# A change to a kernel

A Trainium2 kernel in Tile for eight cores. Each change is traced through the code before it is run; then its result is given, and at the end why.

## The reference

~~~python
import numpy as np
import jax
import jax.numpy as jnp
def _softmax(x, axis=-1):
    return jax.nn.softmax(x, axis=axis)
def _gelu(x):
    return jax.nn.gelu(x, approximate=True)
def _silu(x):
    return jax.nn.silu(x)
def _sigmoid(x):
    return jax.nn.sigmoid(x)
def _layernorm(x, axis=-1, eps=1e-05):
    m = jnp.mean(x, axis=axis, keepdims=True)
    v = jnp.var(x, axis=axis, keepdims=True)
    return (x - m) / jnp.sqrt(v + eps)
def _scatter_add(tgt, idx, src, axis=0):
    return tgt.at[idx].add(src)
def _segment_sum(src, seg, n):
    return jax.ops.segment_sum(src, seg, n)
kernel_name = 'mk_adaln_d1_jaxref_r8_0b6c38'
def setup_float32(seed: int=0):
    np.random.seed(seed)
    _w = jnp.asarray
    def _L0_attn_setup():
        import jax, jax.numpy as jnp
        import numpy as np
        import math
        D_MODEL = 256
        N_HEADS = 16
        D_HEAD = 128
        BATCH = 2
        SEQ = 256
        key = jax.random.key(0)
        ks = jax.random.split(key, 5)
        std = 0.02
        x = jax.random.normal(ks[0], (BATCH, SEQ, D_MODEL), dtype=jnp.float32)
        W_Q = std * jax.random.normal(ks[1], (N_HEADS, D_HEAD, D_MODEL), dtype=jnp.float32)
        W_K = std * jax.random.normal(ks[2], (N_HEADS, D_HEAD, D_MODEL), dtype=jnp.float32)
        W_V = std * jax.random.normal(ks[3], (N_HEADS, D_HEAD, D_MODEL), dtype=jnp.float32)
        W_O = std * jax.random.normal(ks[4], (N_HEADS, D_MODEL, D_HEAD), dtype=jnp.float32)
        return {'x': x, 'W_Q': W_Q, 'W_K': W_K, 'W_V': W_V, 'W_O': W_O}
    _L0_attn_in = _L0_attn_setup()
    def _L0_ffn_setup():
        import jax, jax.numpy as jnp
        import numpy as np
        B, S, D = (4, 256, 256)
        E = 8
        N_SHARE = 2
        N_ROUTED = E - N_SHARE
        H = 1024 // E
        key = jax.random.key(0)
        ks = jax.random.split(key, 12)
        s = 0.02
        return {'x': jax.random.normal(ks[0], (B, S, D), jnp.float32), 'Wg': jax.random.normal(ks[1], (D, E), jnp.float32) * s, 'bg': jnp.zeros((E,), jnp.float32), 'Wgate': jax.random.normal(ks[2], (N_ROUTED, D, H), jnp.float32) * s, 'bgate': jnp.zeros((N_ROUTED, H), jnp.float32), 'Wup': jax.random.normal(ks[3], (N_ROUTED, D, H), jnp.float32) * s, 'bup': jnp.zeros((N_ROUTED, H), jnp.float32), 'Wdown': jax.random.normal(ks[4], (N_ROUTED, H, D), jnp.float32) * s, 'bdown': jnp.zeros((N_ROUTED, D), jnp.float32), 'Ws_up': jax.random.normal(ks[5], (D, N_SHARE * H), jnp.float32) * s, 'bs_up': jnp.zeros((N_SHARE * H,), jnp.float32), 'Ws_down': jax.random.normal(ks[6], (N_SHARE * H, D), jnp.float32) * s, 'bs_down': jnp.zeros((D,), jnp.float32)}
    _L0_ffn_in = _L0_ffn_setup()
    _L0_c = _w((lambda *s: np.random.randn(*s).astype(np.float32) * 0.05)(8, 256))
    _L0_wmod = _w((lambda *s: np.random.randn(*s).astype(np.float32) * 0.05)(256, 6 * 256) * 256 ** (-0.5))
    _d = {'L0_attn_x': _L0_attn_in['x'], 'L0_attn_W_Q': _L0_attn_in['W_Q'], 'L0_attn_W_K': _L0_attn_in['W_K'], 'L0_attn_W_V': _L0_attn_in['W_V'], 'L0_attn_W_O': _L0_attn_in['W_O'], 'L0_ffn_Wg': _L0_ffn_in['Wg'], 'L0_ffn_bg': _L0_ffn_in['bg'], 'L0_ffn_Wgate': _L0_ffn_in['Wgate'], 'L0_ffn_bgate': _L0_ffn_in['bgate'], 'L0_ffn_Wup': _L0_ffn_in['Wup'], 'L0_ffn_bup': _L0_ffn_in['bup'], 'L0_ffn_Wdown': _L0_ffn_in['Wdown'], 'L0_ffn_bdown': _L0_ffn_in['bdown'], 'L0_ffn_Ws_up': _L0_ffn_in['Ws_up'], 'L0_ffn_bs_up': _L0_ffn_in['bs_up'], 'L0_ffn_Ws_down': _L0_ffn_in['Ws_down'], 'L0_ffn_bs_down': _L0_ffn_in['bs_down'], 'L0_c': _L0_c, 'L0_wmod': _L0_wmod}
    _x0 = _d['L0_attn_x']
    _d['L0_attn_x'] = jax.random.normal(jax.random.fold_in(jax.random.key(0), 1), (8, 512, 256), dtype=_x0.dtype)
    del _x0
    return _d
def reference_float32(L0_attn_x, L0_attn_W_Q, L0_attn_W_K, L0_attn_W_V, L0_attn_W_O, L0_ffn_Wg, L0_ffn_bg, L0_ffn_Wgate, L0_ffn_bgate, L0_ffn_Wup, L0_ffn_bup, L0_ffn_Wdown, L0_ffn_bdown, L0_ffn_Ws_up, L0_ffn_bs_up, L0_ffn_Ws_down, L0_ffn_bs_down, L0_c, L0_wmod):
    def _L0_attn_ref(x, W_Q, W_K, W_V, W_O):
        import jax, jax.numpy as jnp
        import numpy as np
        import math
        D_MODEL = 256
        N_HEADS = 16
        D_HEAD = 128
        BATCH = 2
        SEQ = 256
        d_head = W_Q.shape[1]
        seq_len = x.shape[1]
        scale = 1.0 / math.sqrt(d_head)
        q = jnp.einsum('bsd,hed->bhse', x, W_Q)
        k = jnp.einsum('bsd,hed->bhse', x, W_K)
        v = jnp.einsum('bsd,hed->bhse', x, W_V)
        scores = jnp.einsum('bhse,bhme->bhsm', q, k) * scale
        causal = jnp.triu(jnp.ones((seq_len, seq_len), dtype=bool), k=1)
        scores = jnp.where(causal, jnp.float32(-1000000000.0), scores)
        pattern = jax.nn.softmax(scores, axis=-1)
        z = jnp.einsum('bhsm,bhme->bhse', pattern, v)
        out = jnp.einsum('bhse,hde->bsd', z, W_O)
        return out
    def _L0_ffn_ref(x, Wg, bg, Wgate, bgate, Wup, bup, Wdown, bdown, Ws_up, bs_up, Ws_down, bs_down):
        import jax, jax.numpy as jnp
        import numpy as np
        B, S, D = (4, 256, 256)
        E = 8
        N_SHARE = 2
        N_ROUTED = E - N_SHARE
        H = 1024 // E
        b, s, d = x.shape
        T = b * s
        n = Wgate.shape[0]
        xf = x.reshape(T, d)
        gate = xf @ Wg + bg
        vals, ids = jax.lax.top_k(gate, n)
        rows = jnp.arange(T)[:, None]
        masked = jnp.full_like(gate, -jnp.inf).at[rows, ids].set(vals)
        probs = jax.nn.softmax(masked, axis=-1)
        routed_mask = (ids[:, :, None] == jnp.arange(n)).any(axis=1)
        w = probs[:, :n] * routed_mask
        g = jnp.einsum('td,ndh->tnh', xf, Wgate) + bgate
        u = jnp.einsum('td,ndh->tnh', xf, Wup) + bup
        h = jax.nn.silu(g) * u
        eo = jnp.einsum('tnh,nhd->tnd', h, Wdown) + bdown
        routed_out = jnp.einsum('tnd,tn->td', eo, w)
        share = jax.nn.silu(xf @ Ws_up + bs_up) @ Ws_down + bs_down
        return (routed_out + share).reshape(b, s, d)
    x = L0_attn_x
    mod = (_silu(L0_c) @ L0_wmod).reshape(L0_c.shape[0], 6, 1, -1)
    sa, ca, ga, sb, cb, gb = (mod[:, 0], mod[:, 1], mod[:, 2], mod[:, 3], mod[:, 4], mod[:, 5])
    ga = (2 * (ga >= 0) - 1) * jnp.maximum(jnp.abs(ga), 0.25)
    gb = (2 * (gb >= 0) - 1) * jnp.maximum(jnp.abs(gb), 0.25)
    h = _layernorm(x, axis=-1) * (1 + ca) + sa
    x = x + ga * _L0_attn_ref(h, L0_attn_W_Q, L0_attn_W_K, L0_attn_W_V, L0_attn_W_O)
    h = _layernorm(x, axis=-1) * (1 + cb) + sb
    x = x + gb * _L0_ffn_ref(h, L0_ffn_Wg, L0_ffn_bg, L0_ffn_Wgate, L0_ffn_bgate, L0_ffn_Wup, L0_ffn_bup, L0_ffn_Wdown, L0_ffn_bdown, L0_ffn_Ws_up, L0_ffn_bs_up, L0_ffn_Ws_down, L0_ffn_bs_down)
    return x
_drawn_inputs = setup_float32
def setup_float32(seed=0):
    import zlib
    import numpy as np
    out = dict(_drawn_inputs(seed))
    spreads = {'L0_ffn_bg': (0.0, 0.8),
     'L0_ffn_bgate': (0.0, 0.8),
     'L0_ffn_bup': (0.0, 0.8),
     'L0_ffn_bdown': (0.0, 0.8),
     'L0_ffn_bs_up': (0.0, 0.8),
     'L0_ffn_bs_down': (0.0, 1.076)}
    factors = {'L0_attn_W_Q': 8.0,
     'L0_attn_W_K': 8.0,
     'L0_attn_W_V': 6.8,
     'L0_attn_W_O': 6.717,
     'L0_ffn_Wg': 8.0,
     'L0_ffn_Wgate': 8.0,
     'L0_ffn_Wup': 8.0,
     'L0_ffn_Wdown': 8.0,
     'L0_ffn_Ws_up': 4.298,
     'L0_ffn_Ws_down': 4.051}
    for name, (base, spread) in spreads.items():
        noise = np.random.default_rng([zlib.crc32(name.encode()), seed]).standard_normal(out[name].shape)
        drawn = base * np.exp(spread * noise) if base else spread * noise
        out[name] = jnp.asarray(drawn.astype(out[name].dtype))
    for name, factor in factors.items():
        out[name] = (out[name] * factor).astype(out[name].dtype)
    return out
def setup_inputs():
    return {k: jnp.asarray(v).astype(jnp.bfloat16) for k, v in setup_float32(0).items()}
def reference(**inputs):
    out = reference_float32(**{k: v.astype(jnp.float32) for k, v in inputs.items()})
    return jax.tree.map(lambda v: v.astype(jnp.bfloat16), out)
~~~

## The kernel

This version passes the check below.

~~~python
import math
import concourse.bass as bass
import concourse.tile as tile
from concourse import mybir
from concourse.libnrt import ArmIdentity, get_dma_mask_from_physical
F32 = mybir.dt.float32
BF = mybir.dt.bfloat16
ACT = mybir.ActivationFunctionType
ALU = mybir.AluOpType
AX = mybir.AxisListType
POOL = mybir.EngineType.Pool
NH, DH, D, S = 16, 128, 256, 512
NT = 4
TS = ((0, 1, 2), (3,))
NE, H = 6, 128
SCALE = 1.0 / math.sqrt(DH)
EPS = 1e-5
def input_shard_spec():
    b = ("core_a", "core_b", "hbm")
    return {"L0_attn_x": (b, None, None), "L0_c": (b, None)}
def kernel(tc: tile.TileContext, ins: dict, outs: list) -> None:
    nc = tc.nc
    out = outs[0]
    x = ins["L0_attn_x"]
    with (
        tc.sbuf_pool(name="const", bufs=1) as cst,
        tc.sbuf_pool(name="work", bufs=3) as wk,
        tc.psum_pool(name="ps", bufs=8) as ps,
    ):
        xs = cst.tile([128, NT, D], BF, name="xs")
        rows = cst.tile([14, 128], BF, name="rows")
        wmod = cst.tile([128, 2, 6 * D], BF, name="wmod")
        WT = cst.tile([128, 3, 2, NH, 128], BF, name="WT")
        WoT = cst.tile([128, NH, D], BF, name="WoT")
        wg = cst.tile([128, 2, 8], BF, name="wg")
        bg = cst.tile([128, 8], BF, name="bg")
        wga = cst.tile([128, 2, NE, H], BF, name="wga")
        wup = cst.tile([128, 2, NE, H], BF, name="wup")
        wsu = cst.tile([128, 2, 2 * H], BF, name="wsu")
        wdn = cst.tile([128, NE + 2, D], BF, name="wdn")
        bdn = cst.tile([128, D], BF, name="bdn")
        xr = x[0].rearrange("(t p) d -> p t d", p=128)
        cT = cst.tile([128, 2], BF, name="cT")
        nc.sync.dma_start(out=xs[:, 0:2, :], in_=xr[:, 0:2, :])
        nc.scalar.dma_start(out=xs[:, 2:4, :], in_=xr[:, 2:4, :])
        nc.sync.dma_start(out=cT[:], in_=ins["L0_c"][0].rearrange("(k p) -> p k", p=128))
        wmr = ins["L0_wmod"].rearrange("(k p) n -> p k n", p=128)
        def load_t(name, a, b):
            w = ins["L0_attn_" + name][a:b].rearrange("h r c -> (h r) c")
            if name == "W_O":
                dst = WoT[:, a:b, :].rearrange("p h d -> p (h d)")[:, None, :]
            else:
                dst = WT[:, ("W_Q", "W_K", "W_V").index(name), :, a:b, :].rearrange("p k h e -> p k (h e)")
            nc.sync.dma_start_transpose(out=dst, in_=w)
        nc.sync.dma_start(out=wmod[:, :, 0:2 * D], in_=wmr[:, :, 0:2 * D])
        for a, b in ((0, 2), (2, 4)):
            for name in ("W_Q", "W_K", "W_V"):
                load_t(name, a, b)
        nc.sync.dma_start(out=wmod[:, :, 2 * D:], in_=wmr[:, :, 2 * D:])
        for a, b in ((4, 8), (8, 16)):
            for name in ("W_Q", "W_K", "W_V"):
                load_t(name, a, b)
        load_t("W_O", 0, 8)
        def load_ffn(i):
            if i == 0:
                nc.sync.dma_start(out=rows[0:6, :], in_=ins["L0_ffn_bgate"][:, :])
                nc.sync.dma_start(out=rows[6:12, :], in_=ins["L0_ffn_bup"][:, :])
                nc.sync.dma_start(out=rows[12:14, :], in_=ins["L0_ffn_bs_up"][:].rearrange("(a b) -> a b", a=2))
                nc.sync.dma_start(out=bdn[0:6, :], in_=ins["L0_ffn_bdown"][:, :])
                nc.sync.dma_start(out=bdn[6:7, :], in_=ins["L0_ffn_bs_down"][None, :])
            elif i == 1:
                nc.sync.dma_start(out=wdn[:, 0:NE], in_=ins["L0_ffn_Wdown"].rearrange("n p d -> p n d"))
                nc.sync.dma_start(out=wdn[:, NE:], in_=ins["L0_ffn_Ws_down"].rearrange("(n p) d -> p n d", p=128))
            elif i == 2:
                nc.sync.dma_start(out=wg[:], in_=ins["L0_ffn_Wg"].rearrange("(k p) n -> p k n", p=128))
                nc.sync.dma_start(out=bg[0:1, :], in_=ins["L0_ffn_bg"][None, :])
                nc.sync.dma_start(out=wsu[:], in_=ins["L0_ffn_Ws_up"].rearrange("(k p) n -> p k n", p=128))
            else:
                k = i - 3
                for w, name in ((wga, "L0_ffn_Wgate"), (wup, "L0_ffn_Wup")):
                    nc.sync.dma_start(out=w[:, k], in_=ins[name].rearrange("n (k p) h -> k p n h", p=128)[k])
        ident = cst.tile([128, 128], BF, name="ident")
        nc.gpsimd.memset(ident[:], 1.0)
        nc.gpsimd.affine_select(ident[:], ident[:], [[1, 128]], ALU.is_equal, 0.0, base=0, channel_multiplier=-1)
        mhalf = cst.tile([128, NT], F32, name="mhalf")
        nc.gpsimd.memset(mhalf[:], -0.5)
        nc.gpsimd.memset(bdn[:], 0.0)
        nc.gpsimd.memset(bg[:], 0.0)
        ones = cst.tile([128, 128], BF, name="ones")
        nc.vector.memset(ones[:], 1.0)
        shift = cst.tile([128, 1], F32, name="shift")
        nc.vector.memset(shift[:], -18.0)
        V = cst.tile([128, NT, NH, 130], BF, name="V")
        sel = cst.tile([128, NE, 128], BF, name="sel")
        def ln_stats(src, tiles, name, side=lambda i: None):
            n = len(tiles)
            st = wk.tile([128, n, 6], F32, name="st" + name, tag="st")
            mv = wk.tile([128, n, 2], F32, name="mv" + name, tag="mv")
            rs = wk.tile([128, n], F32, name="rs" + name, tag="rs")
            for i, t in enumerate(tiles):
                nc.vector.bn_stats(st[:, i, :], src[:, t, :])
                side(i)
            for i in range(n):
                nc.vector.bn_aggr(mv[:, i, :], st[:, i, :])
            side(n)
            nc.vector.tensor_scalar(rs[:], mv[:, :, 1], EPS, None, ALU.add)
            nc.gpsimd.tensor_tensor(rs[:], rs[:], mhalf[:, 0:n], ALU.pow)
            return mv, rs
        def ln_apply(src, tiles, dst_bf, stats):
            mv, rs = stats
            for i, t in enumerate(tiles):
                nc.vector.tensor_scalar(dst_bf[:, i, :], src[:, t, :], mv[:, i, 0:1], rs[:, i:i + 1],
                                        ALU.subtract, ALU.mult)
        sc_e = cst.tile([128, 2], F32, name="sc_e")
        sc_r = cst.tile([128, 2], F32, name="sc_r")
        sc_f = cst.tile([128, 2], F32, name="sc_f")
        scT = cst.tile([128, 2, 3], BF, name="scT")
        mod = cst.tile([128, 12], F32, name="mod")
        diag = cst.tile([128, 4, 128], BF, name="diag")
        gab = [cst.tile([128, D], BF, name=f"gab{i}") for i in range(2)]
        gb = gab[1]
        rt = cst.tile([128, 14], F32, name="rt")
        def silu_c(i):
            if i == 0:
                nc.vector.tensor_scalar(sc_e[:], sc_e[:], 1.0, None, ALU.add)
            elif i == 1:
                nc.vector.reciprocal(sc_r[:], sc_e[:])
            elif i == 2:
                nc.vector.tensor_tensor(scT[:, :, 0], cT[:], sc_r[:], ALU.mult)
        def mod_h():
            m_ps = ps.tile([128, 4], F32, name="m_psh", tag="b")
            for j in range(4):
                for k in range(2):
                    nc.tensor.matmul(m_ps[:, j:j + 1], wmod[:, k, j * 128:(j + 1) * 128], scT[:, k, 0:1],
                                     start=(k == 0), stop=(k == 1 and j < 2))
                if j >= 2:
                    nc.tensor.matmul(m_ps[:, j:j + 1], ones[0:1, :], ones[0:1, 0:1], start=False, stop=True)
            nc.vector.tensor_copy(mod[:, 0:4], m_ps[:])
        def silu_split():
            nc.vector.tensor_tensor(sc_f[:], cT[:], sc_r[:], ALU.mult)
            for i in range(3):
                if i:
                    nc.vector.tensor_copy(scT[:, :, i], sc_f[:])
                if i < 2:
                    nc.vector.tensor_tensor(sc_f[:], sc_f[:], scT[:, :, i], ALU.subtract)
        def mod_rest():
            m_ps = ps.tile([128, 8, 3], F32, name="m_psr", tag="b")
            for j in range(4, 12):
                for k in range(2):
                    c = (j if j < 6 else j + 4 if j < 8 else j - 2) * 128
                    w = wmod[:, k, c:c + 128]
                    nc.tensor.matmul(m_ps[:, j - 4, :], w, scT[:, k, :], start=(k == 0), stop=(k == 1))
            nc.vector.tensor_reduce(mod[:, 4:12], m_ps[:], AX.X, ALU.add)
            sg = cst.tile([128, 4], F32, name="gsign")
            m = mod[:, 4:8]
            nc.vector.tensor_scalar(sg[:], m, 0.0, 2.0, ALU.is_ge, ALU.mult)
            nc.vector.tensor_scalar(sg[:], sg[:], -1.0, None, ALU.add)
            nc.vector.tensor_tensor(m, m, sg[:], ALU.mult)
            nc.vector.tensor_scalar(m, m, 0.25, None, ALU.max)
            nc.vector.tensor_tensor(m, m, sg[:], ALU.mult)
            for k in range(4):
                nc.vector.tensor_scalar(diag[:, k, :], ident[:], mod[:, 4 + k:5 + k], None, ALU.mult)
            nc.vector.tensor_scalar(mod[:, 10:12], mod[:, 10:12], 1.0, None, ALU.add)
        def gate_row(i):
            g_ps = ps.tile([128, D], F32, name=f"g_ps{i}", tag="b")
            nc.tensor.matmul(g_ps[:], ones[:], diag[:, 2 * i:2 * i + 2, :].rearrange("p a b -> p (a b)"),
                             start=True, stop=True)
            nc.vector.tensor_copy(gab[i][:], g_ps[:])
        def bias_cols():
            rt_ps = ps.tile([128, 14], BF, name="rt_ps", tag="b")
            nc.tensor.transpose(rt_ps[:], rows[:], ident[0:14, 0:14])
            nc.vector.tensor_copy(rt[:], rt_ps[:])
        hn = cst.tile([128, NT, D], BF, name="hn")
        hT = cst.tile([128, 2, S], BF, name="hT")
        wdg = wdn
        bdg = bdn
        tp1 = {}
        def LN1_t(hf):
            for k in range(2):
                tp = tp1[(hf, k)] = ps.tile([128, 256], BF, name=f"tp{k}{hf}", tag="b")
                for i in range(2):
                    nc.tensor.transpose(tp[:, i * 128:(i + 1) * 128], hn[:, hf * 2 + i, k * 128:(k + 1) * 128],
                                        ident[:])
        def LN1_e(hf):
            c = slice(hf * 256, hf * 256 + 256)
            nc.scalar.activation(hT[:, 0, c], tp1[(hf, 0)][:], ACT.Identity, bias=mod[:, 0:1], scale=mod[:, 2:3])
            nc.vector.tensor_scalar(hT[:, 1, c], tp1[(hf, 1)][:], mod[:, 3:4], mod[:, 1:2], ALU.mult, ALU.add)
        QT = cst.tile([128, NH, S], BF, name="QT")
        KT = cst.tile([128, NH, S], BF, name="KT")
        zT = cst.tile([128, NH, S], BF, name="zT")
        def weights_o(h):
            nc.gpsimd.tensor_tensor(WoT[:, h:h + 2, :], WoT[:, h:h + 2, :],
                                    gab[0][:, None, :].broadcast_to([128, 2, D]), ALU.mult)
        pps = {}
        def proj_pe(h, cs):
            for m in range(2):
                if (h, m) not in pps:
                    pps[(h, m)] = ps.tile([128, S], F32, name=f"qk{h}_{m}", tag="b")
                for k in range(2):
                    nc.tensor.matmul(pps[(h, m)][:, cs], WT[:, m, k, h, :], hT[:, k, cs], start=(k == 0), stop=(k == 1))
        def proj_act(h):
            for m, dst in ((0, QT), (1, KT)):
                nc.scalar.activation(dst[:, h, :], pps.pop((h, m))[:], ACT.Copy)
        def proj(h):
            proj_pe(h, slice(0, S))
            proj_act(h)
        def projv(h):
            for t2 in range(2):
                projv_t(h, t2)
        def projv_t(h, t2):
            p_ps = ps.tile([128, 2, 2, 128], F32, name=f"v{h}_{t2}", tag="b")
            for i in range(2):
                t = t2 * 2 + i
                for k in range(2):
                    nc.tensor.matmul(p_ps[:, i], hT[:, k, t * 128:(t + 1) * 128], WT[:, 2, k, h:h + 2, :],
                                     start=(k == 0), stop=(k == 1))
            nc.vector.tensor_copy(V[:, t2 * 2:t2 * 2 + 2, h:h + 2, 0:128], p_ps[:])
        rls = cst.tile([128, NH, NT], F32, name="rls")
        pts = {}
        zs = {}
        def scores(h, half):
            q0, q1 = TS[half][0] * 128, TS[half][-1] * 128 + 128
            for bi, kts in enumerate(((0,), (1, 2)) if half == 0 else ((0, 1, 2, 3),)):
                n = sum(q1 - max(q0, kt * 128) for kt in kts)
                s_ps = ps.tile([128, n], F32, name=f"s{h}_{half}_{bi}", tag="b")
                P = wk.tile([128, n], BF, name=f"p{h}_{half}_{bi}", tag=f"P{n}_{bi}", bufs=4)
                off, dg = 0, []
                for kt in kts:
                    lo = max(q0, kt * 128)
                    w = q1 - lo
                    nc.tensor.matmul(s_ps[:, off:off + w], KT[:, h, kt * 128:(kt + 1) * 128], QT[:, h, lo:lo + w],
                                     start=True, stop=True)
                    for t in range(lo // 128, q1 // 128):
                        pts[(h, kt, t)] = P[:, off + t * 128 - lo:off + t * 128 - lo + 128]
                    if lo == kt * 128:
                        dg.append(off // 128)
                    off += w
                nc.scalar.activation(P[:], s_ps[:], ACT.Exp, bias=shift[:], scale=SCALE)
                d = P[:].rearrange("p (a b) -> p a b", b=128)[:, dg[0]:dg[-1] + 1:max(1, dg[-1] - dg[0]), :]
                nc.gpsimd.affine_select(d, d, [[0, len(dg)], [1, 128]], ALU.is_ge, 0.0, base=0, channel_multiplier=-1)
        def group(h, half):
            if half == 0:
                return [(h, t) for t in TS[0]], rls[:, h, 0:3], zT[:, h, 0:384]
            return [(h, 3), (h + 1, 3)], rls[:, h:h + 2, 3], zT[:, h:h + 2, 384:512]
        pvs = {}
        def pv(h, half):
            pv_pe(h, half)
            pv_dve(h, half)
        def pv_pe(h, half=1):
            items = group(h, half)[0]
            z_ps = pvs[(h, half)] = ps.tile([128, len(items), 130], F32, name=f"z{h}_{half}", tag="b")
            for i, (g, t) in enumerate(items):
                for kt in range(t + 1):
                    nc.tensor.matmul(z_ps[:, i, 0:129], pts.pop((g, kt, t)), V[:, kt, g, 0:129], start=(kt == 0),
                                     stop=(kt == t))
        def pv_dve(h, half=1):
            items, rl, _ = group(h, half)
            n, z_ps = len(items), pvs.pop((h, half))
            nc.vector.reciprocal(rl, z_ps[:, :, 128])
            z = wk.tile([128, n, 128], BF, name=f"zz{h}_{half}", tag=f"zz{half}", bufs=6)
            nc.vector.tensor_tensor(z[:], z_ps[:, :, 0:128], rl[:, :, None].broadcast_to([128, n, 128]), ALU.mult)
            if half == 0:
                nc.sync.dma_start_transpose(out=zT[:, h, 0:384].rearrange("p (a b) -> p a b", b=128),
                                            in_=z[:].rearrange("p a b -> p (a b)"))
            else:
                zs[(h, half)] = z
        def ztrans(h):
            items, _, dst = group(h, 1)
            t_ps = ps.tile([128, 2, 128], BF, name=f"zt{h}", tag="b")
            z = zs.pop((h, 1))
            for i in range(2):
                nc.tensor.transpose(t_ps[:, i, :], z[:, i, :], ident[:])
            if h < 12:
                nc.vector.tensor_copy(dst, t_ps[:])
            else:
                nc.scalar.activation(dst, t_ps[:], ACT.Copy)
        acc = {}
        def wout(h, half):
            if h == 0:
                for t in TS[half][0::2]:
                    n = min(2, TS[half][-1] + 1 - t)
                    a = ps.tile([128, n, D], F32, name=f"o{t}", tag="b")
                    for i in range(n):
                        acc[t + i] = a[:, i, :], i == 0
            for t in TS[half]:
                a, first = acc[t]
                nc.tensor.matmul(a, zT[:, h, t * 128:(t + 1) * 128], WoT[:, h, :],
                                 start=(h == 0 and first), stop=(h == NH - 1), skip_group_check=True)
            if h == NH - 1:
                for t in TS[half]:
                    nc.vector.tensor_tensor(x2[:, t, :], acc[t][0], xs[:, t, :], ALU.add)
        x2 = cst.tile([128, NT, D], F32, name="x2")
        TN = [len(t) for t in TS]
        ws = [cst.tile([128, TN[i], 8], BF, name=f"w{i}") for i in range(2)]
        for i in range(2):
            nc.vector.memset(ws[i][:], 1.0)
        h2T_ = [cst.tile([128, 2, TN[i] * 128], BF, name=f"h2T{i}") for i in range(2)]
        hid_ = [cst.tile([128, NE + 2, TN[i] * 128], BF, name=f"hid{i}") for i in range(2)]
        wT_ = [cst.tile([128, TN[i] * 128], BF, name=f"wT{i}") for i in range(2)]
        st2 = {}
        rtr = {}
        def ln2_stats(half, side=lambda i: None):
            st2[half] = ln_stats(x2, TS[half], f"2{half}", side)
        def ln2_norm(half):
            hn2 = wk.tile([128, TN[half], D], BF, name=f"hn2_{half}", tag=f"hn2{half}", bufs=1)
            ln_apply(x2, TS[half], hn2, st2[half])
            st2[half] = hn2
        def ln2_a(half):
            ln2_stats(half)
            ln2_norm(half)
        def ln2_b(half):
            hn2, h2T = st2[half], h2T_[half]
            tps = []
            for k in range(2):
                tp = ps.tile([128, TN[half] * 128], BF, name=f"tp2{half}_{k}", tag="b")
                tps.append(tp)
                for i in range(TN[half]):
                    nc.tensor.transpose(tp[:, i * 128:(i + 1) * 128], hn2[:, i, k * 128:(k + 1) * 128], ident[:])
            nc.scalar.activation(h2T[:, 0, :], tps[0][:], ACT.Identity, bias=mod[:, 8:9], scale=mod[:, 10:11])
            nc.vector.tensor_scalar(h2T[:, 1, :], tps[1][:], mod[:, 11:12], mod[:, 9:10], ALU.mult, ALU.add)
        def router_a(half):
            h2T, n = h2T_[half], TN[half]
            gt_ps = ps.tile([128, n, 8], F32, name=f"gt{half}", tag="b")
            for i in range(n):
                for k in range(2):
                    nc.tensor.matmul(gt_ps[:, i, :], h2T[:, k, i * 128:(i + 1) * 128], wg[:, k, :],
                                     start=(k == 0), stop=False)
                nc.tensor.matmul(gt_ps[:, i, :], ones[:], bg[:], start=False, stop=True)
            gl = wk.tile([128, n, 8], F32, name=f"gl{half}", tag=f"gl{half}", bufs=1)
            srt = wk.tile([128, n, 8], F32, name=f"srt{half}", tag=f"srt{half}", bufs=1)
            msk = wk.tile([128, n, 8], F32, name=f"msk{half}", tag=f"msk{half}", bufs=1)
            sm = wk.tile([128, n], F32, name=f"sm{half}", tag=f"sm{half}", bufs=1)
            for i in range(n):
                nc.vector.max(srt[:, i, :], gt_ps[:, i, :])
            nc.vector.tensor_tensor(gl[:], gt_ps[:], srt[:, :, 0:1].broadcast_to([128, n, 8]), ALU.subtract)
            nc.scalar.activation(gl[:], gl[:], ACT.Tanh, scale=0.5)
            nc.vector.tensor_tensor(msk[:], gt_ps[:], srt[:, :, 5:6].broadcast_to([128, n, 8]), ALU.is_ge)
            rtr[half] = gl, msk, sm
        def router_c(half):
            gl, msk, sm = rtr[half]
            nc.vector.scalar_tensor_tensor(msk[:], gl[:], 1.0, msk[:], ALU.add, ALU.mult)
            nc.vector.tensor_scalar(gl[:], gl[:], -1.0, 1.0, ALU.mult, ALU.add)
            nc.vector.reciprocal(gl[:], gl[:])
        def router_d(half):
            for i in range(3):
                router_e(half, i)
        def router_e(half, i):
            gl, msk, sm = rtr[half]
            if i == 0:
                nc.vector.tensor_tensor(gl[:], msk[:], gl[:], ALU.mult)
            if i == 1:
                nc.vector.tensor_reduce(sm[:], gl[:], AX.X, ALU.add)
            if i < 2:
                return
            nc.vector.reciprocal(sm[:], sm[:])
            nc.vector.tensor_tensor(ws[half][:, :, 0:6], gl[:, :, 0:6],
                                    sm[:, :, None].broadcast_to([128, TN[half], 6]), ALU.mult)
        def router_b(half):
            w_ps = ps.tile([8, TN[half] * 128], BF, name=f"wps{half}", tag="b")
            for i in range(TN[half]):
                nc.tensor.transpose(w_ps[:, i * 128:(i + 1) * 128], ws[half][:, i, :], ident[:])
            nc.scalar.activation(wT_[half][0:8, :], w_ps[:], ACT.Copy)
        y = hn
        gus = {}
        def gu_pe(half, n):
            h2T, N = h2T_[half], TN[half] * 128
            if (half, n) not in gus:
                if half == 0:
                    gu = [ps.tile([128, N], F32, name=f"gu{half}_{n}_{j}", tag="b")[:] for j in range(2)]
                else:
                    t = ps.tile([128, 2, N], F32, name=f"gu{half}_{n}", tag="b")
                    gu = [t[:, 0], t[:, 1]]
                gus[(half, n)] = [gu, None]
            for j in range(2):
                for k in range(2):
                    w = (wga, wup)[j][:, k, n, :] if n < NE else wsu[:, k, j * 128:(j + 1) * 128]
                    nc.tensor.matmul(gus[(half, n)][0][j], w, h2T[:, k, :], start=(k == 0), stop=(k == 1))
        def gu_act(half, n):
            hid, e = hid_[half], gus[(half, n)]
            if n < NE:
                if e[1] is None:
                    e[1] = wk.tile([128, TN[half] * 128], BF, name=f"sg{half}_{n}", tag=f"sg{half}", bufs=4)
                nc.scalar.activation(e[1][:], e[0][0], ACT.Silu, bias=rt[:, n:n + 1])
            else:
                for j in range(2):
                    nc.scalar.activation(hid[:, NE + j, :], e[0][j], ACT.Silu, bias=rt[:, 12 + j:13 + j])
        def gu_mm(half, n):
            gu_pe(half, n)
            gu_act(half, n)
        def gu_dve(half, n):
            if n < NE:
                gu, sg = gus.pop((half, n))
                nc.vector.scalar_tensor_tensor(hid_[half][:, n, :], gu[1], rt[:, 6 + n:7 + n], sg[:], ALU.add, ALU.mult)
        def ffn_gu(half, n):
            gu_mm(half, n)
            gu_dve(half, n)
        def ffn_w(half, n):
            m, N = (1, 3)[half], TN[half] * 128
            wb = ps.tile([128, m, N], F32, name=f"wb{half}_{n}", tag="b")
            for j in range(m):
                nc.tensor.matmul(wb[:, j], sel[:, n + j, :], wT_[half][:], start=True, stop=True)
            h = hid_[half][:, n:n + m, :]
            if half == 0 and n in (2, 3):
                nc.vector.tensor_tensor(h, h, wb[:], ALU.mult)
                return
            wbs = wk.tile([128, m, N], BF, name=f"wbs{half}_{n}", tag="wbs", bufs=3)
            nc.scalar.activation(wbs[:], wb[:], ACT.Copy)
            eng = nc.gpsimd if half == 0 and n in (0, 1, 4) else nc.vector
            eng.tensor_tensor(h, h, wbs[:], ALU.mult)
        def ffn_down(half, i):
            hid, wT, t = hid_[half], wT_[half], TS[half][i]
            y_ps = ps.tile([128, D], F32, name=f"y{half}_{i}", tag="b")
            order = [NE, NE + 1] + list(range(NE))
            for n in order:
                nc.tensor.matmul(y_ps[:], hid[:, n, i * 128:(i + 1) * 128], wdg[:, n, :], start=(n == NE), stop=False)
            nc.tensor.matmul(y_ps[:], wT[:, i * 128:(i + 1) * 128], bdg[:], start=False, stop=True)
            nc.vector.tensor_tensor(y[:, t, :], y_ps[:], x2[:, t, :], ALU.add)
        def last_tile(p, what):
            if "s" in what:
                scores(2 * p, 1)
                scores(2 * p + 1, 1)
            if "v" in what:
                pv(2 * p - 2, 1)
            if "z" in what and p >= 2:
                ztrans(2 * p - 4)
            for g in (2 * p - 10, 2 * p - 9) if "o" in what else ():
                wout(g, 1)
        def row_check():
            ok = wk.tile([128, 2, NH * NT], BF, name="ok", tag="ok", bufs=1)
            r = rls[:].rearrange("p a b -> p (a b)")
            nc.gpsimd.tensor_scalar(ok[:, 0], r, 1e-22, None, ALU.is_ge)
            nc.gpsimd.tensor_scalar(ok[:, 1], r, 1e22, None, ALU.is_le)
            return ok
        def row_total(ok):
            c_ps = ps.tile([1, 2 * NH * NT], F32, name="c_ps", tag="b")
            nc.tensor.matmul(c_ps[:], ones[:, 0:1], ok[:].rearrange("p a b -> p (a b)"), start=True, stop=True)
            flag = cst.tile([1, 1], mybir.dt.int32, name="flag")
            with nc.allow_low_precision("an exact integer count"):
                nc.vector.tensor_reduce(flag[:], c_ps[:], AX.X, ALU.add)
            return flag
        def safe_attention():
            nc.vector.tensor_copy(x2[:], xs[:])
            fs = ps.tile([128, S], F32, name="fs", tag="b")
            ft = ps.tile([128, S], BF, name="ft", tag="b")
            with tc.For_i(0, NH) as h:
                hs = bass.ds(h, 1)
                for t in range(NT):
                    n = (t + 1) * 128
                    s_ps, t_ps, z_ps, o_ps = fs[:, 0:n], ft[:, 0:n], fs[:, 0:128], fs[:, 128:128 + D]
                    nc.tensor.matmul(s_ps, QT[:, hs, t * 128:n], KT[:, hs, 0:n], start=True, stop=True)
                    sm = wk.tile([128, S], F32, name=f"fsm{t}", tag="fsm", bufs=2)
                    nc.scalar.activation(sm[:, 0:n], s_ps, ACT.Copy, scale=SCALE)
                    nc.gpsimd.affine_select(sm[:, n - 128:n], sm[:, n - 128:n], [[-1, 128]], ALU.is_ge, -1e9, base=0,
                                            channel_multiplier=1)
                    mx = wk.tile([128, 2], F32, name=f"fmx{t}", tag="fmx", bufs=1)
                    nc.vector.tensor_reduce(mx[:, 0:1], sm[:, 0:n], AX.X, ALU.max)
                    nc.vector.tensor_scalar(sm[:, 0:n], sm[:, 0:n], mx[:, 0:1], None, ALU.subtract)
                    nc.scalar.activation(sm[:, 0:n], sm[:, 0:n], ACT.Exp, accum_out=mx[:, 1:2])
                    nc.vector.reciprocal(mx[:, 1:2], mx[:, 1:2])
                    P = wk.tile([128, S], BF, name=f"fp{t}", tag="P512_0", bufs=4)
                    nc.vector.tensor_scalar(P[:, 0:n], sm[:, 0:n], mx[:, 1:2], None, ALU.mult)
                    for kt in range(t + 1):
                        nc.tensor.transpose(t_ps[:, kt * 128:(kt + 1) * 128], P[:, kt * 128:(kt + 1) * 128], ident[:])
                    PT = wk.tile([128, S], BF, name=f"fpt{t}", tag="P512_0", bufs=4)
                    nc.vector.tensor_copy(PT[:, 0:n], t_ps)
                    for kt in range(t + 1):
                        nc.tensor.matmul(z_ps, V[:, kt, hs, 0:128], PT[:, kt * 128:(kt + 1) * 128],
                                         start=(kt == 0), stop=(kt == t))
                    nc.vector.tensor_copy(zT[:, hs, t * 128:n], z_ps)
                    nc.tensor.matmul(o_ps, zT[:, hs, t * 128:n], WoT[:, hs, :], start=True, stop=True)
                    nc.vector.tensor_tensor(x2[:, t, :], x2[:, t, :], o_ps, ALU.add)
        def redo():
            safe_attention()
            for half in range(2):
                ln2_a(half)
                ln2_b(half)
                if half == 0:
                    router_a(0)
                    router_c(0)
                    router_d(0)
                    router_b(0)
                    for n in range(6):
                        gu_pe(0, n)
                        if n < 4:
                            gu_act(0, n)
                        if n < 3:
                            gu_dve(0, n)
        def prep_ffn(n):
            if n < NE + 2:
                nc.gpsimd.tensor_tensor(wdg[:, n], wdn[:, n], gb[:], ALU.mult)
            else:
                nc.gpsimd.tensor_tensor(bdg[:], bdn[:], gb[:], ALU.mult)
        gath = cst.tile([128, 7, NT, D], BF, name="gath")
        def warm(name, n, cols=256):
            d_ps = ps.tile([128, cols], F32, name="warm" + name, tag="b")
            for i in range(n):
                nc.tensor.matmul(d_ps[:].rearrange("p (a b) -> p a b", b=128), ones[:],
                                 ones[:, None, :].broadcast_to([128, cols // 128, 128]), start=True, stop=True)
        def at(f, h, *a):
            if 0 <= h < NH:
                f(h, *a)
        nc.gpsimd.memset(V[:, :, 0:2, 128:130], 1.0)
        ALL = {mybir.EngineType.PE, POOL, mybir.EngineType.SP, mybir.EngineType.DVE, mybir.EngineType.Activation}
        with tc.manual_schedule(engines=ALL):
            nc.scalar.activation(sc_e[:], cT[:], ACT.Exp, scale=-1.0)
            sta = ln_stats(xs, (0, 1), "1a", lambda i: silu_c(i - 2))
            silu_c(1)
            stb = ln_stats(xs, (2, 3), "1b", lambda i: silu_c(i + 2))
            warm("a", 18)
            mod_h()
            ln_apply(xs, (0, 1), hn, sta)
            warm("b", 3)
            LN1_t(0)
            ln_apply(xs, (2,), hn[:, 2:3, :], (stb[0][:, 0:1], stb[1][:, 0:1]))
            LN1_e(0)
            ln_apply(xs, (3,), hn[:, 3:4, :], (stb[0][:, 1:2], stb[1][:, 1:2]))
            warm("c", 3)
            proj_pe(0, slice(0, 256))
            LN1_t(1)
            LN1_e(1)
            projv_t(0, 0)
            nc.gpsimd.memset(V[:, :, 2:NH, 128:130], 1.0)
            silu_split()
        with tc.manual_schedule(engines={mybir.EngineType.PE, POOL, mybir.EngineType.SP}):
            proj_pe(0, slice(256, S))
            proj_act(0)
            projv_t(0, 1)
            proj(1)
            wos = {5: 0, 7: 2, 8: 4, 9: 6, 10: 8, 11: 10, 12: 12, 13: 14}
            wouts = {h: (h - 6,) for h in range(6, 10)} | {10: (4, 5), 11: (6, 7), 12: (8, 9)}
            wouts |= {h: (h - 3,) for h in range(13, 16)} | {17: (13,), 18: (14,), 19: (15,)}
            for h in range(NH + 4):
                at(scores, h, 0)
                if h % 2 == 1:
                    at(projv, h + 1)
                if h < NH - 1:
                    at(pv, h - 1, 0)
                at(proj, h + 2)
                for g in wouts.get(h, ()) if h != NH - 1 else ():
                    wout(g, 0)
                if h in wos:
                    weights_o(wos[h])
                if h == 1:
                    mod_rest()
                if h == 3:
                    gate_row(0)
                if h == 4:
                    load_t("W_O", 8, 16)
                if 5 <= h < 10:
                    load_ffn(h - 5)
                if h == 1:
                    nc.gpsimd.memset(sel[:], 1.0)
                if h == 3 or h == 4:
                    for w in wT_[h - 3:h - 2]:
                        nc.gpsimd.memset(w[:], 0.0)
                if h == 2:
                    nc.gpsimd.affine_select(sel[:], sel[:], [[1, NE], [0, 128]], ALU.is_equal, 0.0, base=0,
                                            channel_multiplier=-1)
                if h == 8:
                    gate_row(1)
                    bias_cols()
                if h >= NH - 1:
                    last_tile(h - NH + 1, "s")
                if h == NH - 1:
                    pv(h - 1, 0)
                    for g in wouts[h]:
                        wout(g, 0)
                if h == NH:
                    pv(NH - 1, 0)
                if h >= NH:
                    last_tile(h - NH + 1, "v" if h == NH else "vz")
                if 9 <= h < 15:
                    prep_ffn(h - 9)
                elif h >= 17:
                    prep_ffn(h - 11)
        with tc.manual_schedule(engines={mybir.EngineType.PE, POOL, mybir.EngineType.DVE, mybir.EngineType.Activation}):
            last_tile(5, "svzo")
            last_tile(6, "s")
            ln2_stats(0)
            last_tile(6, "vzo")
            last_tile(7, "s")
            nc.scalar.activation(sc_e[:], pts[(NH - 1, 3, 3)][:, 0:2], ACT.Silu)
            ln2_norm(0)
            last_tile(7, "vzo")
            pv_pe(14)
            wout(6, 1)
            wout(7, 1)
            ln2_b(0)
            pv_dve(14)
            for g in range(8, 12):
                wout(g, 1)
            last_tile(8, "z")
            router_a(0)
            gu_mm(0, 0)
            last_tile(9, "z")
            wout(12, 1)
            wout(13, 1)
            gu_mm(0, 1)
            ok = row_check()
            router_c(0)
            gu_dve(0, 0)
            wout(14, 1)
            wout(15, 1)
            router_e(0, 0)
            ln2_stats(1, lambda i: router_e(0, i + 1))
            nc.gpsimd.memset(gath[:, :, 0, 0], 0.0)
            gu_dve(0, 1)
            gu_mm(0, 2)
            flag = row_total(ok)
            gu_mm(0, 3)
            ln2_norm(1)
            gu_dve(0, 2)
            router_b(0)
            gu_pe(0, 4)
            ln2_b(1)
            gu_pe(0, 5)
        total = nc.values_load(flag[0:1, 0:1], min_val=0, max_val=256 * NH * NT,
                               skip_runtime_bounds_check_because="two tests of 128 * NH * NT rows")
        with tc.If(total != 256 * NH * NT, preferred_fallthrough_block=False):
            redo()
        with tc.manual_schedule(engines={mybir.EngineType.PE, POOL, mybir.EngineType.DVE, mybir.EngineType.Activation}):
            gu_act(0, 4)
            gu_dve(0, 3)
            gu_pe(1, 0)
            router_a(1)
            gu_dve(0, 4)
            ffn_w(0, 0)
            gu_act(0, 5)
            router_c(1)
            gu_mm(0, 6)
            ffn_w(0, 1)
            gu_dve(0, 5)
            router_d(1)
            gu_act(1, 0)
            ffn_w(0, 2)
            ffn_w(0, 3)
            gu_dve(1, 0)
            router_b(1)
            ffn_w(0, 4)
            ffn_gu(1, 1)
            ffn_w(0, 5)
            ffn_gu(1, 2)
            ffn_gu(1, 3)
            ffn_gu(1, 4)
            ffn_down(0, 0)
            ffn_gu(1, 5)
            ffn_w(1, 0)
            ffn_gu(1, 6)
            ffn_down(0, 1)
            ffn_w(1, 3)
            ffn_down(0, 2)
            ffn_down(1, 0)
        arms = [ArmIdentity(k, n=128) for k in range(128)]
        by_logical = {a.logical: a.pa for a in arms}
        pieces = [(0, 1), (1, 2), (2, 3), (3, 4)]
        with tc.collective(replica_groups=[list(range(8))], shared_outs=[gath[:]], sems=len(pieces)) as cc:
            for arm in tc.SwitchCoreId([POOL, mybir.EngineType.SP], n=128):
                r = arm.logical % 8
                base = arm.logical - r
                dst = by_logical[base]
                for (t0, t1), recv in zip(pieces, cc.sems):
                    if r == 0:
                        inc = sum(bin(get_dma_mask_from_physical(by_logical[base + k].phys, dst.phys)).count("1")
                                  for k in range(1, 8))
                        cc.wait_entry_barrier(synchronizes=[gath[:, :, t0:t1, :]])
                        cc.wait_inc(recv, inc, acquire=[gath[:, :, t0:t1, :]])
                        nc.sync.dma_start(out=out[0, t0 * 128:t1 * 128].rearrange("(t p) d -> p t d", p=128),
                                          in_=y[:, t0:t1, :])
                        for t in range(t0, t1):
                            nc.sync.dma_start(out=out[1:8, t * 128:(t + 1) * 128].rearrange("r p d -> p r d"),
                                              in_=gath[:, :, t, :])
                    else:
                        cc.remote_dma(gath[:, r - 1, t0:t1, :], y[:, t0:t1, :], remote_sem=recv, pid=dst.pnc,
                                      routing_id=dst.rid,
                                      dma_engine_mask=get_dma_mask_from_physical(arm.pa.phys, dst.phys))
~~~

## The check

Each version is built for the chip and then run in the instruction-level simulator with its race detector on. The run must end, and the outputs must be finite and agree with the reference within bounds. A version can fail by a data race, a semaphore race, a deadlock, NaN or inf, wrong values, a read of memory that it has not written, or a refusal by the build. The simulator fills memory that was never written with NaN and refuses most reads of bytes that still belong to an earlier tile. Tile gives a tile its slot at its first write; tiles of one tag take their slots in the order in which the code first writes them, while other ready work may be reordered; a deadlock over slots is found when the kernel is built.

## Change 1, to the kernel above

~~~diff
--- before.py
+++ after.py
@@ -336,10 +336,11 @@
             nc.scalar.activation(gl[:], gl[:], ACT.Tanh, scale=0.5)
             nc.vector.tensor_tensor(msk[:], gt_ps[:], srt[:, :, 5:6].broadcast_to([128, n, 8]), ALU.is_ge)
             rtr[half] = gl, msk, sm
-        def router_c(half):
+        def router_c(half, side=lambda: None):
             gl, msk, sm = rtr[half]
             nc.vector.scalar_tensor_tensor(msk[:], gl[:], 1.0, msk[:], ALU.add, ALU.mult)
             nc.vector.tensor_scalar(gl[:], gl[:], -1.0, 1.0, ALU.mult, ALU.add)
+            side()
             nc.vector.reciprocal(gl[:], gl[:])
         def router_d(half):
             for i in range(3):
@@ -410,9 +411,8 @@
         def ffn_down(half, i):
             hid, wT, t = hid_[half], wT_[half], TS[half][i]
             y_ps = ps.tile([128, D], F32, name=f"y{half}_{i}", tag="b")
-            order = [NE, NE + 1] + list(range(NE))
-            for n in order:
-                nc.tensor.matmul(y_ps[:], hid[:, n, i * 128:(i + 1) * 128], wdg[:, n, :], start=(n == NE), stop=False)
+            for k, n in enumerate((0, 1, 2, 3, NE, NE + 1, 5, 4)):
+                nc.tensor.matmul(y_ps[:], hid[:, n, i * 128:(i + 1) * 128], wdg[:, n, :], start=(k == 0), stop=False)
             nc.tensor.matmul(y_ps[:], wT[:, i * 128:(i + 1) * 128], bdg[:], start=False, stop=True)
             nc.vector.tensor_tensor(y[:, t, :], y_ps[:], x2[:, t, :], ALU.add)
         def last_tile(p, what):
@@ -623,20 +623,28 @@
             gu_dve(0, 3)
             gu_pe(1, 0)
             router_a(1)
+            gu_act(1, 0)
             gu_dve(0, 4)
             ffn_w(0, 0)
             gu_act(0, 5)
-            router_c(1)
-            gu_mm(0, 6)
+            router_c(1, lambda: gu_dve(1, 0))
+            gu_pe(0, 6)
             ffn_w(0, 1)
             gu_dve(0, 5)
-            router_d(1)
-            gu_act(1, 0)
+            router_e(1, 0)
             ffn_w(0, 2)
+            router_e(1, 1)
             ffn_w(0, 3)
-            gu_dve(1, 0)
+            router_e(1, 2)
+            gu_mm(1, 1)
+            ffn_w(0, 4)
+            gu_act(0, 6)
+            ffn_w(0, 5)
+            gu_dve(1, 1)
+            ffn_gu(1, 2)
+            ffn_gu(1, 3)
             router_b(1)
-            ffn_w(0, 4)
+            ffn_gu(1, 4)
             ffn_gu(1, 1)
             ffn_w(0, 5)
             ffn_gu(1, 2)
~~~

### Trace

1. Hunks, in order.
 - `router_c` gains `side`, called between its second and third vector instruction. It touches `gl1`, `msk1` and whatever the callee touches.
 - `ffn_down` changes its accumulation order to `(0, 1, 2, 3, NE, NE + 1, 5, 4)`, with `start=(k == 0)`. It touches `y_ps` (tag "b"), `hid_` and `wdg`.
 - The last compute block reorders calls and adds lines. Touched: PSUM tag "b" (8 slots), tags `sg1` (4) and `wbs` (3), `hid_[0]`, `hid_[1]`, `ws[1]`, `wT_[1]`.

2. `router_c(1, lambda: gu_dve(1, 0))`: is `gus[(1, 0)]` complete at that point? `gu_pe(1, 0)` creates the entry. `gu_act(1, 0)` now stands directly after `router_a(1)` and fills `e[1]` with `sg1_0`. `gu_dve` pops `[gu, sg]` with both set and writes `hid_[1][:, 0]`, which shares nothing with `gl` or `msk`. The reciprocal still reads `gl` after `tensor_scalar(gl, -1, 1)` has written it. The other callers take the default `side`, a no-op.

3. Do the ACT and DVE orders form a cycle here?
 - ACT: `gu_act(0,4)`, Tanh, `gu_act(1,0)`, copy of `wb0_0`, `gu_act(0,5)`.
 - DVE: `gu_dve(0,3)`, max, subtract, is_ge, `gu_dve(0,4)`, two router_c operations, `gu_dve(1,0)`, reciprocal.
 - Tanh needs the subtract, which depends only on `gt1` from PE. `gu_dve(0,4)` needs the first ACT instruction, and `gu_dve(1,0)` the third. Each arrow points backwards in both lists, so there is no cycle.

4. `ffn_down`: eight indices, n = 0,1,2,3,6,7,5,4, each of 0..7 once. Trip k=0 has start=True on n=0, k=4 is n=6 with start=False, and k=7 is n=4. The bias matmul closes with stop=True. The Trainium skill says the first matmul of a group clears the written bits and later ones add; that holds with `start=(k == 0)`. Sum order aside, the result is unchanged.

5. `gu_pe(0, 6)` followed later by `gu_act(0, 6)`: `gus[(0, 6)]` stays until then, and the `else` branch writes `hid_[0][:, 6]` and `[:, 7]`. Both are written before `ffn_down(0, 0)`. Fine.

6. PSUM slots. On entry the still-live tiles are `gu0_3_1`, two of `gu0_4` and two of `gu0_5`. Then, in first-write order: `gu1_0`, `gt1`, `wb0_0`, `gu0_6_0`, `gu0_6_1`, `wb0_1`, `wb0_2`, `wb0_3`, `gu1_1`, `wb0_4`, `wb0_5`. The longest lived are the `gu0_6` pair, freed by `gu_act(0, 6)`. Counting from `gu0_6_0`, the eighth tile is `wb0_5`, so the next one, `gu1_2`, may need that slot. `gu_act(0, 6)` is on ACT ahead of the copy of `wb0_5`, and behind the copy of `wb0_4`, whose matmul PE issued earlier. `gu0_5_1` is freed by `gu_dve(0, 5)`, needing only `gu_act(0, 5)`. No release waits for a later PE instruction.

7. `router_e(1, 0)`, `(1, 1)`, `(1, 2)` spell out `router_d(1)`, spaced by `ffn_w(0, 2)` and `ffn_w(0, 3)`, which multiply `hid_[0]` on DVE from PSUM. `ws[1]` is written by `router_e(1, 2)` before `router_b(1)` transposes it, and `wT_[1]` is written before `ffn_w(1, 0)`. Order kept.

8. What do the context lines at the end of the hunk leave behind? The added lines include `gu_mm(1, 1)`, `ffn_w(0, 4)`, `gu_act(0, 6)`, `ffn_w(0, 5)`, `gu_dve(1, 1)`, `ffn_gu(1, 2)`, `ffn_gu(1, 3)` and, after `router_b(1)`, `ffn_gu(1, 4)`. The unmarked lines `ffn_gu(1, 1)`, `ffn_w(0, 5)`, `ffn_gu(1, 2)` follow, and after the hunk `ffn_gu(1, 3)`, `ffn_gu(1, 4)`, `ffn_down(0, 0)` remain. So experts 1 to 4 of half 1 run twice, and `ffn_w(0, 5)` runs twice.

9. Repeated `ffn_gu(1, n)`: does it break anything? `gu_dve` pops the key, so the second call makes new `gu1_n` and `sg1_n` tiles and overwrites `hid_[1][:, n]` with the same product from unchanged `h2T`. `ffn_w(1, 0)` and `ffn_w(1, 3)` come after all of them, so no scaling is lost. Repeated tile names already occur in this file: `redo` calls `ln2_b` and `gu_pe` again with identical names. Tag `sg1` has four slots and each is released by the `gu_dve` of the same call. Only extra time.

10. Repeated `ffn_w(0, 5)`: is it idempotent? With half 0 and n=5 the code goes past the `n in (2, 3)` return, copies `wb` to `wbs`, and executes `eng.tensor_tensor(h, h, wbs[:], ALU.mult)` with `eng` = nc.vector. It is in place. First call: `hid_[0][:, 5]` = h·w5. Second: h·w5·w5. Nothing rewrites that slice between, since `gu_dve(0, 5)` stands before both and half 0 has no other call for n=5. `ffn_down(0, 0..2)` then reads h·w5² against `wdg[:, 5]`.

11. Can the error stay inside the bounds? It covers 384 of 512 rows on every core. w5 is a softmax weight below one, zero where expert 5 is masked. The expert weights are scaled by 8: g and u have standard deviation near 0.16·16 ≈ 2.6, h is several units, and Wdown (0.16·√128 ≈ 1.8) gives an expert output of several units. With w5 about 0.15 to 0.5, the lost part w5(1−w5) is 0.13 to 0.25 of it; after |gb| ≥ 0.25 this is a few tenths on many elements, against outputs of order one to two. The tolerance is not printed, but that is far above bf16 rounding.

12. Races from the second multiplication: Tile tracks `hid_[0]`, for the reads and writes of `h` on DVE as well as for PE's reads. Tag `wbs` has three slots in ACT order 0_0, 0_1, 0_4, 0_5, 0_5, 1_0, 1_3, each released by an earlier pool or vector multiply. Nothing stops the run or yields NaN.

13. Weighing: the reorder, the side call and the new accumulation order hold. The left-over `ffn_w(0, 5)` squares the routing weight of expert 5 in half 0 on every schedule. The forecast is a run that ends with finite but wrong outputs.

Verdict before the run: it gives wrong values (chance of passing: 3 in 100).

### Result

The version gave wrong values.

~~~text
AssertionError: relative error 6.305705e-02 > 2e-2
assert 0.06305704603831061 < 0.02
~~~

## Trying a fix

Step 10 found this fault, with step 8's list of left-over lines: the second `ffn_w(0, 5)` explains the relative error 6.305705e-02, above the bound 2e-2. The repair removes that call and, as the same slip, the stale second calls `ffn_gu(1, 1)` to `ffn_gu(1, 4)`.

~~~diff
--- before.py
+++ after.py
@@ -646,9 +646,4 @@
             router_b(1)
             ffn_gu(1, 4)
-            ffn_gu(1, 1)
-            ffn_w(0, 5)
-            ffn_gu(1, 2)
-            ffn_gu(1, 3)
-            ffn_gu(1, 4)
             ffn_down(0, 0)
             ffn_gu(1, 5)
~~~

Each `hid_[0][:, n]` for n below 6 is then scaled exactly once before `ffn_down(0, 0)`, and experts 1 to 4 of half 1 are still computed before `ffn_w(1, 0)` and `ffn_w(1, 3)`. The remaining risk is the eight slots of tag "b": `gu1_2` may wait for a `gu0_6` tile, which `gu_act(0, 6)` frees, and later tiles are released by instructions already queued. No cycle shows, and the new summation order only changes rounding. Chance of passing: 95 in 100.

The patched version passed the check.

The run confirms that the five deleted calls held the whole failure, and it cures the fault: the expert 5 slice is scaled once. The reordering, the side call and the new `ffn_down` order stay and pass together; no run tested any of them alone, nor the deletion of the `ffn_gu` lines apart from `ffn_w(0, 5)`. The patched version was not run on a chip. Nothing the change set out to do is given up.

## Why change 1 failed

The rule comes from the code: an in-place multiply is not idempotent, so each slice may pass through `ffn_w` once after `gu_dve` has written it. The kernel before the change called `ffn_w(0, 5)` once, after `gu_dve(0, 5)`. The four deleted `ffn_gu` lines overwrite and do not multiply in place. The arithmetic is the same on a chip, so the failing version's output would be wrong there too (not run).

The trace in hindsight. Step 10 decided it. Step 3 is false in "the subtract, which depends only on `gt1` from PE": it also reads `srt[:, :, 0:1]`, written by `nc.vector.max`. No cycle follows, because the max comes earlier on the same engine.

Step 11 rested on estimates: the range of w5, the output size and the unprinted tolerance. The failing run settles that doubt. The patched version settles that the reordered calls, the side call and the new `ffn_down` order pass the check together. It does not test the repeated `ffn_gu` calls of step 9, which it drops.

To carry over. When a change moves calls upward in a schedule, count each call before and after by its arguments. A left-over copy of an overwriting call leaves the values alone only if its inputs are unchanged and nothing has updated its output in place since the first call; a second `ffn_gu(1, n)` after the `ffn_w` of that slice would undo the scaling. A left-over in-place multiply such as `ffn_w` applies its factor again.
